# A change to a kernel

A Trainium2 kernel in raw Bass. Each change is traced through the code before it is run; then its result is given, and at the end why.

## The inputs

The reference program's inputs, by name, type and shape:

~~~text
L0_attn_hidden_states: float32 [1, 2048, 512]
L0_attn_w_in: float32 [1284, 512]
L0_attn_conv_w: float32 [768, 4]
L0_attn_conv_b: float32 [768]
L0_attn_A_log: float32 [4]
L0_attn_D: float32 [4]
L0_attn_dt_bias: float32 [4]
L0_attn_w_out: float32 [512, 512]
L0_attn_ln1_w: float32 [512]
L0_attn_ln2_w: float32 [512]
L0_attn_gate_w: float32 [1792, 512]
L0_attn_up_w: float32 [1792, 512]
L0_attn_down_w: float32 [512, 1792]
L0_ffn_qweight: int32 [512, 512]
L0_ffn_scales: float32 [512, 8]
L0_ffn_zeros: float32 [512, 8]
L0_ffn_lora_A: float32 [16, 512]
L0_ffn_lora_B: float32 [512, 16]
L0_ffn_bias: float32 [512]
~~~

## The kernel

This version passes the check below. Parts that the changes do not touch are left out, as marked.

~~~python
from contextlib import ExitStack
import concourse.bass as bass
from concourse import mybir
ALU = mybir.AluOpType
ACT = mybir.ActivationFunctionType
F32 = mybir.dt.float32
F16 = mybir.dt.float16
BF16 = mybir.dt.bfloat16
I32 = mybir.dt.int32
AX_X = mybir.AxisListType.X
P = 128
EPS = 1e-5
# ... lines 13 to 17 left out
GROUP = 64
# ... lines 19 to 28 left out
def after(eng, event, count):
    sem, start = event if isinstance(event, tuple) else (event, 0)
    if isinstance(count, Index):
        assert count.least + start > 0, (sem, count.least)
        eng.wait_ge(sem, count.value + start)
    elif count > 0:
        eng.wait_ge(sem, count + start)
def build(nc, x_in, w_in_t, conv_w, conv_b, a_log, d_skip, dt_bias, w_out_t, ln1_w, ln2_w,
          gate_t, up_t, down_t, q_t, scales_t, zeros_t, lora_a, lora_b_t, bias, out):
    T, DM = x_in.shape
    KB = DM // P
    NPROJ = w_in_t.shape[1]
    H = a_log.shape[1]
    DI = w_out_t.shape[0]
    CONV = conv_w.shape[0]
    CB = CONV // P
    NTAP = conv_w.shape[1]
    ZB = DI // P
    INTER = gate_t.shape[1]
    RANK = lora_a.shape[0]
    ST = 512
    NS = T // ST
    CH = ST // P
    NCH = T // P
    PAIR = 2 * P
    NP = INTER // PAIR
    assert ZB == H == KB == 4 and CB == 2 + H and NTAP == 4 and INTER % PAIR == 0
    LORA_SCALE = 1.0 / RANK
    ctx = ExitStack()
    with ctx:
        def sb(name, shape, dt=F32):
            return ctx.enter_context(nc.sbuf_tensor(name, shape, dt))
        def sem(name):
            return ctx.enter_context(nc.semaphore(name))
# ... lines 63 to 65 left out
        raw_gu = sb("raw_gu", [P, 2, KB, PAIR])
        raw_d = sb("raw_d", [P, 2, DM])
        xs = sb("xs", [P, NCH, DM])
        h2T = [sb(f"h2T{p}", [P, KB, T], F16) for p in range(2)]
        stage = sb("stage", [P, KB * NPROJ])
        raw_in = stage[:, :].rearrange("p (k n) -> p k n", k=KB)
        xbc = stage[:, 0:CB * ST].rearrange("p (b t) -> p b t", b=CB)
        szs = stage[:, CB * ST:(CB + ZB) * ST].rearrange("p (h t) -> p h t", h=ZB)
# ... lines 74 to 82 left out
        w_gu = [half[:, 2048 * p:2048 * (p + 1)].rearrange("p (g k n) -> p g k n", g=2, k=KB) for p in range(2)]
        w_dn = [half[:, 4096 + 1024 * p:5120 + 1024 * p].rearrange("p (b n) -> p b n", b=2) for p in range(2)]
# ... lines 85 to 93 left out
        th = sb("th", [P, 2, ST])
        tm = sb("tm", [P, 2, 2, P])
        Ld = sb("Ld", [P, H, P])
        S = sb("S", [P, 2, H, P])
        ecs = sb("ecs", [P, H, P])
# ... lines 99 to 107 stand in the diff
               for p in range(2)] for s in range(2)]
# ... lines 109 to 120 left out
        ln1 = sb("ln1", [P, KB])
# ... lines 122 to 127 stand in the diff
        d_f = sb("d_f", [P, 1])
        d_i = sb("d_i", [P, 1])
        d_ih = sb("d_ih", [P, 1])
        mx3 = sb("mx3", [P, 3])
        mxa3 = sb("mxa3", [P, 3])
        pw3 = sb("pw3", [P, 3])
        sw3 = sb("sw3", [P, 3])
# ... lines 135 to 155 left out
        wv = sb("wv", [P, 2, H])
# ... lines 157 to 164 stand in the diff
            return PS[:, b, :].rearrange("p (h q) -> p h q", h=H)
        def blocks(b):
            return PS[:, b, :].rearrange("p (k t) -> p k t", k=KB)
        def chunk_of(t, c):
            return t[:, bass.ds(at(c), 1), :].rearrange("p o n -> p (o n)")
# ... lines 170 to 181 stand in the diff
                 "bx bxc cs msk lex dcx wv ecs gl g Sm Sd cp xd yt y ss stt "
                 "n1 wo x2 sq ms r2 h2n t2 hi2 lo2 xsd").split()
        E = {n: sem("e_" + n) for n in names}
        for n in "gu tnb vb pr hib lob d dev wa wb whb fdx mxb alb scx scb dsx dsc".split():
            E[n] = sem("b_" + n)
# ... lines 187 to 191 left out
        W = {n: (s, FIRST if any(n in of for of in STARTED.values()) else 0) for n, s in E.items()}
# ... lines 193 to 195 left out
        def apart(eng):
            eng.sem_inc(spare["vector" if eng is nc.vector else "gpsimd"], 1)
        block = ctx.enter_context(nc.Block())
        @block.sync
        def _(sp_):
            def load_x(c, j):
# ... lines 202 to 216 stand in the diff
            for dst, src in ((al, a_log), (dsk, d_skip), (dtb, dt_bias)):
                sp_.dma_start(dst[:, :], src.broadcast_to([P, H])).then_inc(s_small, 16)
            sp_.dma_start(ln1[:, :], ln1_w).then_inc(s_small, 16)
# ... lines 220 to 226 stand in the diff
            def load_pair(p):
                cols = bass.ds(at(p * PAIR), PAIR)
                sp_.dma_start(raw_gu[:, 0, :, :], gate_v[:, :, cols]).then_inc(s_raw, 16)
                sp_.dma_start(raw_gu[:, 1, :, :], up_v[:, :, cols]).then_inc(s_raw, 16)
                sp_.dma_start(raw_d[:, :, :], down_t[cols, :].rearrange("(b p) n -> p b n", p=P)).then_inc(s_raw, 16)
# ... lines 232 to 247 left out
            for k in range(2):
                sp_.wait_ge(s_o[k], 16 * (NCH // 2 + 1))
        @block.gpsimd
        def _(po):
            n_self = [0]
            def chain(ins):
                n_self[0] += 1
# ... lines 255 to 260 stand in the diff
            chain(po.memset(tri[:, :], 1.0))
            chain(po.affine_select(out=tri[:, :], in_=tri[:, :], compare_op=ALU.is_ge, fill=0.0,
                                   base=0, pattern=[[1, P]], channel_multiplier=-1))
            chain(po.memset(mask[:, :], 0.0))
            chain(po.affine_select(out=mask[:, :], in_=mask[:, :], compare_op=ALU.is_ge, fill=MASKED,
                                   base=0, pattern=[[1, P]], channel_multiplier=-1))
# ... lines 267 to 274 left out
            def ln0(c, j):
                after(po, W["ve0"], c + 1)
                rsqrt(r0[:, :], mv0[:, 2:3]).then_inc(E["r0"], 1)
            def xb(c, j):
                after(po, W["n0"], c + 1)
                po.tensor_tensor(x_t[:, j, :], x_t[:, j, :], hb[:, :], ALU.add).then_inc(E["xb"], 1)
# ... lines 281 to 296 left out
            def scan_help1(c, j):
                cols = slice(j * P, (j + 1) * P)
                after(po, W["ecs"], c + 1)
                after(po, W["g"], c + 1)
                po.tensor_tensor(xbc[:, 2:CB, cols], xbc[:, 2:CB, cols], ecs[:, :, :], ALU.mult).then_inc(E["cp"], 1)
                after(po, W["Sm"], c + 1)
                po.tensor_tensor(S[:, j % 2, :, :], S[:, j % 2, :, :], d_diag[:, :, :], ALU.add).then_inc(E["Sd"], 1)
            def rms2(c, j):
                after(po, W["sq"], c + 1)
                apart(po)
                po.tensor_scalar(rt[:, 3:4], ssq[:, :], 1.0 / DM, EPS, ALU.mult, ALU.add).then_inc(E["ms"], 1)
                after(po, W["ms"], c + 1)
# ... lines 309 to 314 stand in the diff
                    ln0(n, 0)
                    xb(n, 0)
                    ln0(n + 1, 1)
                    if not scan:
                        resident_max(1)
                for j in range(CH):
                    c = i * CH + j
                    if nxt and j < CH - 1:
                        xb(n + (j + 1), j + 1)
                    if nxt and j < CH - 2:
                        ln0(n + (j + 2), j + 2)
                    if nxt:
                        ln1_chain(n + j, j)
                    if scan and j < CH - 1:
# ... lines 329 to 349 stand in the diff
                after(po, W["c_ve"], c + 1)
                rsqrt(rN[:, k:k + 1], mvN[:, k, 2:3]).then_inc(E["c_r"], 1)
                after(po, W["c_n"], c + 1)
                po.tensor_tensor(chunk_of(xs, c), chunk_of(xs, c), hb[:, :], ALU.add).then_inc(E["c_xb"], 1)
# ... lines 354 to 356 left out
        @block.scalar
# ... lines 358 to 363 stand in the diff
                ac.wait_ge(e_scale, 2)
                ac.activation(w_in[0][:, :, :], raw_in, ACT.Copy, scale=sw[:, 1:2]).then_inc(e_whi, 1)
            def hi0(c, j):
                after(ac, W["t0"], c + 1)
                after(ac, W["f"], c + -1)
                ac.activation(nT[j % 2][0], blocks(B_TA), ACT.Copy, scale=ACT_SCALE).then_inc(E["hi0"], 1)
            def hi1(c, j):
                after(ac, W["t1"], c + 1)
                ac.activation(hT[0][:, :, j * P:(j + 1) * P], blocks(B_TA), ACT.Copy, scale=ACT_SCALE).then_inc(E["hi1"], 1)
            def hi2(c):
                after(ac, W["t2"], c + 1)
                ac.activation(tokens_of(h2T[0], c), blocks(B_TB), ACT.Copy, scale=ACT_SCALE).then_inc(E["hi2"], 1)
# ... lines 376 to 392 left out
            def scan_exp(c, j):
                s = j % 2
                after(ac, W["cp"], c)
                ac.activation(ecs[:, :, :], heads(B_CS), ACT.Exp).then_inc(E["ecs"], 1)
                ac.activation(g_last[:, s, :], heads(B_CS)[:, :, P - 1:P].rearrange("p h o -> p (h o)"), ACT.Exp).then_inc(E["gl"], 1)
            def scan2(c, j):
                s = j % 2
                after(ac, W["wv"], c + 1)
# ... lines 401 to 406 stand in the diff
                after(ac, W["tap"], i * CB + (b - 1))
                after(ac, W["hst"], i * CB + (b + 1 - CB))
                ac.activation(pre[:, w, 0:NTAP - 1], hist[:, b, :], ACT.Copy)
                ac.activation(pre[:, w, NTAP - 1:], bank(B_G + PLACE[b] % 2), ACT.Copy)
                last = ac.activation(xbc[:, b, :], bank(B_G + PLACE[b] % 2), ACT.Identity, scale=cw[:, b, NTAP - 1:NTAP], bias=cb[:, b:b + 1])
                last.then_inc(E["cva"], 1)
                after(ac, W["cva"], i * CB + (b + 1))
                ac.activation(hist[:, b, :], pre[:, w, ST:], ACT.Copy).then_inc(E["hst"], 1)
            def tanh(i, b):
                after(ac, W["sl"], i * CB + b)
                after(ac, W["tap"], i * CB + (b + 1))
                ac.activation(th[:, 0, :], xbc[:, b, :], ACT.Tanh).then_inc(E["tnh"], 1)
# ... lines 419 to 425 stand in the diff
                    norm2(i * CH + -1, CH - 1)
                conv(i, 1)
# ... lines 428 to 440 stand in the diff
            def body(i, scan, nxt):
                if nxt:
                    n = (i + 1) * CH
                for j in range(CH):
# ... lines 445 to 449 left out
                    if scan and j < CH - 1:
# ... lines 451 to 471 stand in the diff
                    scan2(n, 0)
                else:
                    norm2(c, CH - 1)
                    hi2(c)
            body(-1, False, True)
# ... lines 477 to 490 stand in the diff
                hi_gu(1)
                ac.activation(w_dn[0], raw_d[:, :, :], ACT.Copy, scale=sw3[:, 2:3]).then_inc(E["whb"], 1)
            def step(p, k):
# ... lines 494 to 503 left out
                else:
                    dst = mA[0][:, k, :]
                ac.activation(dst, gp[:, k % 2, :], ACT.Copy).then_inc(E["hib"], 1)
            def pair(p, nxt):
                for k in range(2 * NS):
                    step(p, k)
                    if k == 0:
# ... lines 511 to 517 stand in the diff
            pair(NP - 1, False)
            def c_hi(c, k):
                after(ac, W["c_t"], c + 1)
                after(ac, W["c_f"], c + -1)
                ac.activation(cT[k][0], blocks(k), ACT.Copy, scale=ACT_SCALE).then_inc(E["c_hi"], 1)
# ... lines 523 to 528 left out
        def _(ve):
            n_self = [0]
            def chain(ins):
                n_self[0] += 1
                ins.then_inc(e_dve, 1)
                ve.wait_ge(e_dve, n_self[0])
            def link(ins, s, count):
                ins.then_inc(s, 1)
                after(ve, (s, 0), count)
# ... lines 538 to 540 left out
            def power_of_two(pw_, sw_, top, link_):
                link_(ve.tensor_scalar(top, top, TINY, None, ALU.max))
                link_(ve.tensor_scalar(pw_.bitcast(I32), top.bitcast(I32), 0x7F800000, None, ALU.bitwise_and))
                link_(ve.tensor_scalar(sw_.bitcast(I32), pw_.bitcast(I32), 0x7F800000, None, ALU.bitwise_xor))
                link_(ve.tensor_scalar(sw_, sw_, 2.0 ** (W_TOP - 1), None, ALU.mult))
            def stats(src, mv, stat, e_link, base, e_ve):
# ... lines 547 to 550 left out
                ve.tensor_scalar(mv[:, 2:3], mv[:, 1:2], EPS, None, ALU.add).then_inc(e_ve, 1)
# ... lines 552 to 554 left out
            def norm0(c, j):
# ... lines 556 to 567 stand in the diff
            ve.sem_inc(e_scale, 1)
            chain(ve.tensor_scalar(d_f[:, :], pw[:, 0:1], 0.5 * 2.0 ** -W_TOP / ACT_SCALE, None, ALU.mult))
            prep0(0, 0)
            ve.wait_ge(e_whi, 1)
# ... lines 572 to 583 stand in the diff
                chain(ve.tensor_scalar(d_i[:, :], pw[:, 1:2], 2.0 ** -W_TOP / ACT_SCALE, None, ALU.mult))
                chain(ve.tensor_scalar(d_ih[:, :], d_i[:, :], 0.5, None, ALU.mult))
                chain(ve.tensor_scalar(cw[:, :, :], cw[:, :, :], d_ih[:, :], None, ALU.mult))
                chain(ve.tensor_scalar(cb[:, :], cb[:, :], 0.5, None, ALU.mult))
                ve.wait_ge(e_aexp, 1)
# ... lines 589 to 596 left out
            def lo0(c, j):
                after(ve, W["hi0"], c + 1)
                lo(nT[j % 2][1], B_TA, nT[j % 2][0]).then_inc(E["lo0"], 1)
            def lo1(c, j):
                after(ve, W["hi1"], c + 1)
                cols = slice(j * P, (j + 1) * P)
                lo(hT[1][:, :, cols], B_TA, hT[0][:, :, cols]).then_inc(E["lo1"], 1)
            def lo2(c):
                after(ve, W["hi2"], c + 1)
                lo(tokens_of(h2T[1], c), B_TB, tokens_of(h2T[0], c)).then_inc(E["lo2"], 1)
# ... lines 607 to 634 left out
            def gated(c, j):
                cols = slice(j * P, (j + 1) * P)
                after(ve, W["yt"], c + 1)
                ve.scalar_tensor_tensor(szs[:, :, cols], heads(B_YT), d_ih[:, :], szs[:, :, cols], ALU.mult, ALU.mult).then_inc(E["y"], 1)
            def advance(c, j):
                s = j % 2
                after(ve, W["ss"], c + 1)
                after(ve, W["gl"], c + 1)
                for h in range(H):
                    last = ve.scalar_tensor_tensor(state[:, h, :], state[:, h, :], g_last[:, s, h:h + 1], heads(B_SS)[:, h, :],
                                                   ALU.mult, ALU.add)
                last.then_inc(E["stt"], 1)
# ... lines 647 to 654 left out
            def taps(i, b):
# ... lines 656 to 658 left out
                for k in range(NTAP - 1):
                    ins = ve.scalar_tensor_tensor(xbc[:, b, :], pre[:, w, k:k + ST], cw[:, b, k:k + 1], xbc[:, b, :],
# ... lines 661 to 663 left out
                ins.then_inc(E["tap"], 1)
            def silu(i, b):
                after(ve, W["tnh"], i * CB + (b + 1))
# ... lines 667 to 673 stand in the diff
                n = [0]
                def lk(ins):
                    n[0] += 1
                    link(ins, E["spx"], base + n[0])
# ... lines 678 to 699 left out
            def win(i, scan):
                taps(i, 0)
                taps(i, 1)
# ... lines 703 to 717 stand in the diff
                if nxt:
# ... lines 719 to 721 left out
                for j in range(CH):
                    c = i * CH + j
                    if j == 0:
# ... lines 725 to 730 left out
                            weights(c + 1, 1)
# ... lines 732 to 749 stand in the diff
                                norm0(n + (j + 1), j + 1)
                            lo1(n + (j - 1), j - 1)
                        if scan:
                            renorm(c, j)
                        if nxt:
                            if j < CH - 2:
                                prep0(n + (j + 2), j + 2)
# ... lines 757 to 781 stand in the diff
# ... lines 782 to 785 left out
                else:
                    lo2(c)
            body(-1, False, True)
# ... lines 789 to 827 stand in the diff
                link(ve.tensor_scalar(d_tmp[:, :], pw3[:, 0:1], pw3[:, 1:2], pw3[:, 2:3], ALU.mult, ALU.mult), E["dsx"], p + 1)
# ... lines 829 to 843 left out
            def pair(p, nxt):
                descale(p)
                for k in range(2 * NS):
# ... lines 847 to 853 left out
                    if nxt and k == NS + 1:
                        scales(p + 1)
                    if nxt and k == 2 * NS - 2:
# ... lines 857 to 865 stand in the diff
                pair(Index(reg, 1), True)
            pair(NP - 1, False)
# ... lines 868 to 902 left out
        def _(pe):
            start(pe, "tensor")
            def transpose4(b, src):
                for k in range(KB):
                    last = pe.transpose(blocks(b)[:, k, :], src[:, k * P:(k + 1) * P], ident[:, :])
                return last
            def product(out_, lhs, rhs, n_k, first=True, last=True):
                todo = [(k, a, b) for k in range(n_k) for a, b in PARTS]
# ... lines 911 to 920 stand in the diff
                if j == 1:
                    after(pe, W["lo0"], c)
                if j >= 2:
                    after(pe, W["lo1"], c + -1)
                transpose4(B_TA, n0).then_inc(E["t0"], 1)
# ... lines 926 to 929 left out
            def t1(c, j):
                after(pe, W["hn"], c + 1)
                after(pe, W["lo0"], (c + 2) if j < CH - 1 else (c + 1))
                after(pe, W["lo1"], c)
                transpose4(B_TA, hn).then_inc(E["t1"], 1)
            def t2(c, scans_copied):
                after(pe, W["h2n"], c + 1)
                after(pe, W["bxc"], scans_copied)
                after(pe, W["lo2"], c)
                transpose4(B_TB, h2n).then_inc(E["t2"], 1)
            at_place = {PLACE[b]: DI + b * P for b in range(CB)} | {PLACE_Z[h]: h * P for h in range(ZB)}
            def win(i, scan):
                NB = CB + ZB
                after(pe, W["lo1"], i * CH + CH)
                for q in range(NB):
                    if q == 0:
                        after(pe, W["Sm"], i * CH)
                    elif q == 1:
# ... lines 948 to 957 stand in the diff
                    if q == 5:
                        after(pe, W["stt"], i * CH)
                        for j in range(CH):
                            last = product(PS[:, B_SS, j * H:(j + 1) * H], lambda a, b, k: hT[a][:, k, j * P:(j + 1) * P],
# ... lines 962 to 966 left out
            def s1(c, i, j):
# ... lines 968 to 973 left out
                if j == CH - 1:
                    after(pe, W["lo2"], c + -2)
                for n in range(2):
# ... lines 977 to 992 stand in the diff
            def s2_diag(c, j):
                s = j % 2
                cols = slice(j * P, (j + 1) * P)
                after(pe, W["Sd"], c + 1)
                after(pe, W["bxc"], c + 1)
                after(pe, W["y"], c)
                pe.matmul(heads(B_YT), tm[:, s, 0, :], S[:, s, :, :], start=True, stop=False)
            def s2_state(c, j):
                s = j % 2
                cols = slice(j * P, (j + 1) * P)
                after(pe, W["cp"], c + 1)
                after(pe, W["stt"], c)
                for h in range(H):
                    last = pe.matmul(heads(B_YT)[:, h, :], state[:, h, :], xbc[:, 2 + h, cols], start=False, stop=h == H - 1)
# ... lines 1007 to 1016 stand in the diff
                if nxt:
                    n = (i + 1) * CH
                for j in range(CH):
                    c = i * CH + j
                    if j == 0:
                        if scan:
# ... lines 1023 to 1062 stand in the diff
            body(NS - 1, True, False)
# ... lines 1064 to 1075 left out
            def down(p, i):
# ... lines 1077 to 1079 left out
                for t in range(CH):
                    n = p * (NS * CH) + (i * CH + t)
                    after(pe, W["dev"], n + -(CH - 1))
# ... lines 1083 to 1100 stand in the diff
                after(pe, W["c_n"], c + 1)
# ... lines 1102 to 1155 left out
~~~

## The check

Each version is built for the chip and then run in the instruction-level simulator with its race detector on. The run must end, and the outputs must be finite and agree with the reference within bounds. A version can fail by a data race, a semaphore race, a deadlock, NaN or inf, wrong values, a read of memory that it has not written, or a refusal by the build. The simulator fills memory that was never written with NaN and refuses most reads of bytes that still belong to an earlier tile.

## Change 1, to the kernel above

~~~diff
--- before.py
+++ after.py
@@ -99,9 +99,11 @@
         xds = sb("xds", [P, 2, H, P])
         state = sb("state", [P, H, P])
         q_raw = h2T[0][:, :, :].rearrange("p k t -> p (k t)").bitcast(I32)[:, 0:KB * DM].rearrange("p (k n) -> p k n", k=KB)
-        z_bc = h2T[0][:, :, :].rearrange("p k t -> p (k t)").bitcast(F32)[:, KB * DM:2 * KB * DM].rearrange("p (k n) -> p k n", k=KB)
-        s_bc = h2T[1][:, :, :].rearrange("p k t -> p (k t)").bitcast(F32)[:, 0:KB * DM].rearrange("p (k n) -> p k n", k=KB)
         wf = h2T[1][:, :, :].rearrange("p k t -> p (k t)").bitcast(F32)[:, KB * DM:2 * KB * DM].rearrange("p (k n) -> p k n", k=KB)
+        NG = zeros_t.shape[0]
+        zt = sb("zt", [NG, DM])
+        sc = sb("sc", [NG, DM])
+        sel = sb("sel", [NG, KB, P])
         la = sb("la", [RANK, DM])
         lb = sb("lb", [RANK, DM])
         cT = [[x_t[:, s, p * 256:(p + 1) * 256].bitcast(F16).rearrange("p (k t) -> p k t", k=KB)
@@ -122,6 +124,7 @@
         ln2 = sb("ln2", [P, KB])
         mhalf = sb("mhalf", [P, 1])
         mx = sb("mx", [P, 2])
+        mxk = sb("mxk", [P, KB])
         mxa = sb("mxa", [P, 2])
         pw = sb("pw", [P, 2])
         sw = sb("sw", [P, 2])
@@ -157,8 +160,8 @@
         g_last = sb("g_last", [P, 2, H])
         PS = ctx.enter_context(nc.psum_tensor("PS", [P, 8, 512], F32))
         B_FO, B_WO, B_TA, B_TB, B_G, B_CS, B_YT, B_SS = range(8)
-        PLACE = [0, 1] + [3 + 2 * h for h in range(H)]
-        PLACE_Z = [2 + 2 * h for h in range(H)]
+        PLACE = [0, 1] + [2 + 2 * h for h in range(H)]
+        PLACE_Z = [3 + 2 * h for h in range(H)]
         def bank(b):
             return PS[:, b, :]
         def heads(b):
@@ -170,12 +173,12 @@
         def tokens_of(t, c):
             return t[:, :, bass.ds(at(c * P), P)]
         s_x = [sem(f"s_x{j}") for j in range(CH)]
-        s_q = sem("s_q"); s_la = sem("s_la"); s_small = sem("s_small")
-        s_win = sem("s_win"); s_wout = sem("s_wout"); s_raw = sem("s_raw")
+        s_q = [sem(f"s_q{k}") for k in range(KB)]; s_la = sem("s_la"); s_small = sem("s_small")
+        s_win = [sem(f"s_win{k}") for k in range(KB)]; s_wout = sem("s_wout"); s_raw = sem("s_raw")
         s_o = [sem(f"s_o{k}") for k in range(2)]
         e_const = sem("e_const"); e_lora = sem("e_lora"); e_prep = sem("e_prep")
         e_max = sem("e_max"); e_all = sem("e_all"); e_scale = sem("e_scale"); e_whi = sem("e_whi"); e_wlo = sem("e_wlo")
-        e_aexp = sem("e_aexp"); e_dve = sem("e_dve"); e_pool = sem("e_pool")
+        e_aexp = sem("e_aexp"); e_fold = sem("e_fold"); e_sel = sem("e_sel"); e_wf = sem("e_wf"); e_dve = sem("e_dve"); e_pool = sem("e_pool")
         spare = {n: sem("e_spare_" + n) for n in ("vector", "gpsimd")}
         names = ("st0 ve0 r0 n0 xb t0 hi0 lo0 f x1 st1 ve1 lc rr hn t1 hi1 lo1 mrc "
                  "pi cva hst tapx tap tnh sl tnz slz dtm spx dtp spu dta csm ncs "
@@ -202,15 +205,15 @@
                 sp_.dma_start(x_t[:, j, :], x_in[bass.ds(at(c * P), P), :]).then_inc(s_x[j], 16)
             for k in range(2):
                 sp_.sem_inc(s_o[k], 16)
-            load_x(0, 0)
-            sp_.dma_start(q_raw, q_t.rearrange("(k p) n -> p k n", p=P)).then_inc(s_q, 16)
-            for g in range(2):
-                rows = slice(g * GROUP, (g + 1) * GROUP)
-                for dst, src in ((z_bc, zeros_t), (s_bc, scales_t)):
-                    row = src.rearrange("(k g) n -> g k n", g=2)[g:g + 1, :, :]
-                    sp_.dma_start(dst[rows, :, :], row.broadcast_to([GROUP, KB, DM])).then_inc(s_q, 16)
+            q_v = q_t.rearrange("(k p) n -> p k n", p=P)
+            w_in_v = w_in_t.rearrange("(k p) n -> p k n", p=P)
+            sp_.dma_start(zt[:, :], zeros_t).then_inc(s_la, 16)
+            sp_.dma_start(sc[:, :], scales_t).then_inc(s_la, 16)
             sp_.dma_start(la[:, :], lora_a).then_inc(s_la, 16)
             sp_.dma_start(lb[:, :], lora_b_t).then_inc(s_la, 16)
+            for k in range(KB):
+                sp_.dma_start(q_raw[:, k, :], q_v[:, k, :]).then_inc(s_q[k], 16)
+            load_x(0, 0)
             sp_.dma_start(hb[:, :], bias.broadcast_to([P, DM])).then_inc(s_small, 16)
             sp_.dma_start(cw[:, :, :], conv_w.rearrange("(b p) t -> p b t", p=P)).then_inc(s_small, 16)
             sp_.dma_start(cb[:, :], conv_b).then_inc(s_small, 16)
@@ -220,7 +223,8 @@
             sp_.dma_start(ln2[:, :], ln2_w).then_inc(s_small, 16)
             for j in range(1, CH):
                 load_x(j, j)
-            sp_.dma_start(raw_in, w_in_t.rearrange("(k p) n -> p k n", p=P)).then_inc(s_win, 16)
+            for k in range(KB):
+                sp_.dma_start(raw_in[:, k, :], w_in_v[:, k, :]).then_inc(s_win[k], 16)
             sp_.dma_start(w_out[:, :, :], w_out_t.rearrange("(h p) n -> p h n", p=P)).then_inc(s_wout, 16)
             gate_v = gate_t.rearrange("(k p) f -> p k f", p=P)
             up_v = up_t.rearrange("(k p) f -> p k f", p=P)
@@ -255,6 +259,12 @@
                 ins.then_inc(e_pool, 1)
                 po.wait_ge(e_pool, n_self[0])
             start(po, "gpsimd")
+            chain(po.memset(sel[:, :, :], 1.0))
+            chain(po.affine_select(out=sel[:, :, :], in_=sel[:, :, :], compare_op=ALU.is_ge, fill=0.0,
+                                   base=0, pattern=[[P, KB], [1, P]], channel_multiplier=-GROUP))
+            chain(po.affine_select(out=sel[:, :, :], in_=sel[:, :, :], compare_op=ALU.is_ge, fill=0.0,
+                                   base=GROUP - 1, pattern=[[-P, KB], [-1, P]], channel_multiplier=GROUP))
+            po.sem_inc(e_sel, 1)
             chain(po.memset(ident[:, :], 0.0))
             chain(po.affine_select(out=ident[:, :], in_=ident[:, :], compare_op=ALU.not_equal, fill=1.0,
                                    base=0, pattern=[[-1, P]], channel_multiplier=1))
@@ -309,6 +319,14 @@
                 rsqrt(r2[:, j % 2:j % 2 + 1], rt[:, 3:4]).then_inc(E["r2"], 1)
                 after(po, W["x2"], c + 1)
                 po.tensor_tensor(chunk_of(xs, c), chunk_of(xs, c), x2[:, j % 2, :], ALU.add).then_inc(E["xsd"], 1)
+            def resident_max(n):
+                po.wait_ge(e_max, n + 1)
+                po.partition_all_reduce(mxa[:, n:n + 1], mx[:, n:n + 1], P, bass.bass_isa.ReduceOp.max).then_inc(e_all, 1)
+            def pair_max(p):
+                after(po, W["mxb"], p + 1)
+                apart(po)
+                po.partition_all_reduce(mxa3[:, :], mx3[:, :], P, bass.bass_isa.ReduceOp.max).then_inc(E["alb"], 1)
+            resident_max(0)
             def body(i, scan, nxt):
                 if nxt:
                     n = (i + 1) * CH
@@ -329,21 +347,14 @@
                         scan_help1(c + 1, j + 1)
                     if scan:
                         rms2(c, j)
+                    if not nxt and j == 1:
+                        pair_max(0)
                 if nxt:
                     scan_help1(n, 0)
-            def resident_max(n):
-                po.wait_ge(e_max, n + 1)
-                po.partition_all_reduce(mxa[:, n:n + 1], mx[:, n:n + 1], P, bass.bass_isa.ReduceOp.max).then_inc(e_all, 1)
-            def pair_max(p):
-                after(po, W["mxb"], p + 1)
-                apart(po)
-                po.partition_all_reduce(mxa3[:, :], mx3[:, :], P, bass.bass_isa.ReduceOp.max).then_inc(E["alb"], 1)
-            resident_max(0)
             body(-1, False, True)
             with po.Fori(0, NS - 1) as reg:
                 body(Index(reg, 0), True, True)
             body(NS - 1, True, False)
-            pair_max(0)
             with po.Fori(1, NP) as reg:
                 pair_max(Index(reg, 1))
             def c_norm(c, k):
@@ -358,6 +369,9 @@
         def _(ac):
             ac.wait_ge(s_small, 16 * 8)
             ac.activation(a_neg[:, :], al[:, :], ACT.Exp).then_inc(e_aexp, 1)
+            for k in range(KB):
+                ac.wait_ge(s_win[k], 16)
+                ac.activation(raw_in[:, k, :], raw_in[:, k, :], ACT.Copy, scale=ln1[:, k:k + 1]).then_inc(e_fold, 1)
             ac.wait_ge(e_scale, 1)
             ac.activation(w_ffn[0][:, :, :], wf, ACT.Copy, scale=sw[:, 0:1]).then_inc(e_whi, 1)
             def w_in_hi():
@@ -401,6 +415,14 @@
                 for h in range(H):
                     last = ac.activation(xds[:, s, h, :], tm[:, s, 0, :], ACT.Copy, scale=wv[:, s, h:h + 1])
                 last.then_inc(E["xd"], 1)
+            def hi_gu(x):
+                for g in range(2):
+                    last = ac.activation(w_gu[0][:, g, :, x * P:(x + 1) * P], raw_gu[:, g, :, x * P:(x + 1) * P], ACT.Copy, scale=sw3[:, g:g + 1])
+                return last
+            def cut_a(p):
+                after(ac, W["scb"], p + 1)
+                after(ac, W["gu"], p * (2 * NS) + (-NS))
+                hi_gu(0).then_inc(E["whb"], 1)
             def conv(i, b):
                 w = b % 2
                 after(ac, W["pi"], i * (CB + ZB) + (PLACE[b] + 1))
@@ -419,7 +441,7 @@
             def tanh_z(i, h):
                 after(ac, W["slz"], i * ZB + h)
                 after(ac, W["pi"], i * (CB + ZB) + (PLACE_Z[h] + 1))
-                ac.activation(th[:, 1, :], bank(B_G), ACT.Tanh, scale=d_ih[:, :]).then_inc(E["tnz"], 1)
+                ac.activation(th[:, 1, :], bank(B_CS), ACT.Tanh, scale=d_ih[:, :]).then_inc(E["tnz"], 1)
             def win(i, scan):
                 conv(i, 0)
                 if scan:
@@ -428,13 +450,11 @@
                 tanh(i, 0)
                 if scan:
                     hi2(i * CH + -1)
-                tanh_z(i, 0)
                 tanh(i, 1)
                 for h in range(H):
                     conv(i, 2 + h)
-                    if h < H - 1:
-                        tanh_z(i, h + 1)
-                    if h == 1:
+                    tanh_z(i, h)
+                    if h == 2:
                         after(ac, W["dtp"], i + 1)
                         ac.activation(sp[:, 2, :], sp[:, 1, :], ACT.Exp).then_inc(E["spu"], 1)
                     tanh(i, 2 + h)
@@ -451,21 +471,22 @@
                         scan1(c + 1, j + 1)
                     if nxt and j == 0:
                         hi0(n, 0)
-                    if nxt and 0 < j < CH - 1:
-                        hi0(n + (j + 1), j + 1)
                     if scan and j < CH - 1:
                         scan_exp(c + 1, j + 1)
                         scan2(c + 1, j + 1)
-                    if nxt and j == 0:
-                        hi0(n + 1, 1)
+                    if nxt and j < CH - 1:
+                        hi0(n + (j + 1), j + 1)
+                    if scan and j:
+                        hi2(c + -1)
+                    if nxt and j == CH - 1:
+                        hi1(n + j, j)
                     if scan:
-                        if j:
-                            hi2(c + -1)
                         square(c, j)
-                    if nxt and not scan and j == 1:
+                    if nxt and not scan and j == 2:
                         w_in_hi()
+                    if not nxt and j == 2:
+                        cut_a(0)
                 if nxt:
-                    hi1(n + (CH - 1), CH - 1)
                     win(i + 1, scan)
                     scan1(n, 0)
                     scan_exp(n, 0)
@@ -477,14 +498,6 @@
             with ac.Fori(0, NS - 1) as reg:
                 body(Index(reg, 0), True, True)
             body(NS - 1, True, False)
-            def hi_gu(x):
-                for g in range(2):
-                    last = ac.activation(w_gu[0][:, g, :, x * P:(x + 1) * P], raw_gu[:, g, :, x * P:(x + 1) * P], ACT.Copy, scale=sw3[:, g:g + 1])
-                return last
-            def cut_a(p):
-                after(ac, W["scb"], p + 1)
-                after(ac, W["gu"], p * (2 * NS) + (-NS))
-                hi_gu(0).then_inc(E["whb"], 1)
             def cut_b(p):
                 after(ac, W["gu"], p * (2 * NS))
                 after(ac, W["d"], p * (NS * CH))
@@ -511,7 +524,6 @@
                         cut_b(p)
                     if nxt and k == 2 * NS - 2:
                         cut_a(p + 1)
-            cut_a(0)
             pair(0, True)
             with ac.Fori(1, NP - 1) as reg:
                 pair(Index(reg, 1), True)
@@ -556,12 +568,14 @@
                 after(ve, W["r0"], c + 1)
                 after(ve, W["t0"], c)
                 ve.tensor_scalar(n0[:, :], x_t[:, j, :], mv0[:, 0:1], r0[:, :], ALU.subtract, ALU.mult).then_inc(E["n0"], 1)
-            ve.wait_ge(s_q, 16 * 5)
-            chain(ve.tensor_tensor(wf, q_raw, z_bc, ALU.subtract))
-            chain(ve.tensor_tensor(wf, wf, s_bc, ALU.mult))
-            ve.wait_ge(e_lora, 1)
             for k in range(KB):
-                chain(ve.scalar_tensor_tensor(wf[:, k, :], bank(B_G + k), LORA_SCALE, wf[:, k, :], ALU.mult, ALU.add))
+                b = 4 * (k % 2)
+                ve.wait_ge(s_q[k], 16)
+                ve.wait_ge(e_lora, k + 1)
+                chain(ve.tensor_tensor(wf[:, k, :], q_raw[:, k, :], bank(b), ALU.subtract))
+                chain(ve.tensor_tensor(wf[:, k, :], wf[:, k, :], bank(b + 1), ALU.mult))
+                ve.scalar_tensor_tensor(wf[:, k, :], bank(b + 2), LORA_SCALE, wf[:, k, :], ALU.mult, ALU.add).then_inc(e_wf, 1)
+            ve.wait_ge(e_wf, KB)
             ve.tensor_reduce(mx[:, 0:1], wf, mybir.AxisListType.XY, ALU.max, apply_absolute_value=True).then_inc(e_max, 1)
             ve.wait_ge(e_all, 1)
             power_of_two(pw[:, 0:1], sw[:, 0:1], mxa[:, 0:1], chain)
@@ -572,12 +586,13 @@
             ve.scalar_tensor_tensor(w_ffn[1][:, :, :].rearrange("p k n -> p (k n)"), wf.rearrange("p k n -> p (k n)"),
                                     sw[:, 0:1], w_ffn[0][:, :, :].rearrange("p k n -> p (k n)"),
                                     ALU.mult, ALU.subtract).then_inc(e_wlo, 1)
-            def w_in_max():
-                ve.wait_ge(s_win, 16)
-                ve.wait_ge(s_small, 16 * 8)
-                for k in range(KB):
-                    chain(ve.tensor_scalar(raw_in[:, k, :], raw_in[:, k, :], ln1[:, k:k + 1], None, ALU.mult))
-                ve.tensor_reduce(mx[:, 1:2], raw_in, mybir.AxisListType.XY, ALU.max, apply_absolute_value=True).then_inc(e_max, 1)
+            def w_in_max(ks):
+                for k in ks:
+                    ve.wait_ge(e_fold, k + 1)
+                    chain(ve.tensor_reduce(mxk[:, k:k + 1], raw_in[:, k, :], AX_X, ALU.max, apply_absolute_value=True))
+                if KB - 1 not in ks:
+                    return
+                ve.tensor_reduce(mx[:, 1:2], mxk[:, :], AX_X, ALU.max).then_inc(e_max, 1)
                 ve.wait_ge(e_all, 2)
                 power_of_two(pw[:, 1:2], sw[:, 1:2], mxa[:, 1:2], chain)
                 ve.sem_inc(e_scale, 1)
@@ -667,7 +682,39 @@
                 ve.scalar_tensor_tensor(xbc[:, b, :], th[:, 0, :], 1.0, xbc[:, b, :], ALU.add, ALU.mult).then_inc(E["sl"], 1)
             def silu_z(i, h):
                 after(ve, W["tnz"], i * ZB + (h + 1))
-                ve.scalar_tensor_tensor(szs[:, h, :], th[:, 1, :], 1.0, bank(B_G), ALU.add, ALU.mult).then_inc(E["slz"], 1)
+                ve.scalar_tensor_tensor(szs[:, h, :], th[:, 1, :], 1.0, bank(B_CS), ALU.add, ALU.mult).then_inc(E["slz"], 1)
+            def fold(p):
+                after(ve, s_raw, (p + 1) * 48)
+                lnb = ln2[:, :].unsqueeze(2).broadcast_to([P, KB, PAIR])
+                base = p * 2
+                for g in range(2):
+                    link(ve.tensor_tensor(raw_gu[:, g, :, :], raw_gu[:, g, :, :], lnb, ALU.mult), E["fdx"], base + (g + 1))
+                for g in range(2):
+                    ve.tensor_reduce(mx3[:, g:g + 1], raw_gu[:, g, :, :], mybir.AxisListType.XY, ALU.max, apply_absolute_value=True)
+                ve.tensor_reduce(mx3[:, 2:3], raw_d[:, :, :], mybir.AxisListType.XY, ALU.max, apply_absolute_value=True).then_inc(E["mxb"], 1)
+            def scales(p):
+                n = [0]
+                def lk(ins):
+                    n[0] += 1
+                    link(ins, E["scx"], p * 4 + n[0])
+                after(ve, W["alb"], p + 1)
+                power_of_two(pw3[:, :], sw3[:, :], mxa3[:, :], lk)
+                assert n[0] == 4
+                ve.sem_inc(E["scb"], 1)
+            def lo_gu(x):
+                cols = slice(x * P, (x + 1) * P)
+                for g in range(2):
+                    last = ve.scalar_tensor_tensor(w_gu[1][:, g, :, cols], raw_gu[:, g, :, cols], sw3[:, g:g + 1], w_gu[0][:, g, :, cols],
+                                                   ALU.mult, ALU.subtract)
+                return last
+            def cut_a(p):
+                after(ve, W["whb"], p * 2 + 1)
+                lo_gu(0).then_inc(E["wa"], 1)
+            def cut_b(p):
+                after(ve, W["whb"], p * 2 + 2)
+                lo_gu(1).then_inc(E["wb"], 1)
+                ve.scalar_tensor_tensor(w_dn[1].rearrange("p b n -> p (b n)"), raw_d[:, :, :].rearrange("p b n -> p (b n)"), sw3[:, 2:3],
+                                        w_dn[0].rearrange("p b n -> p (b n)"), ALU.mult, ALU.subtract).then_inc(E["wb"], 1)
             N_SP = 16
             def softplus(i):
                 base = i * N_SP
@@ -703,15 +750,13 @@
                 silu(i, 0)
                 if scan:
                     lo2(i * CH + -1)
-                silu_z(i, 0)
                 silu(i, 1)
                 for h in range(H):
                     taps(i, 2 + h)
-                    if h < H - 1:
-                        silu_z(i, h + 1)
-                    if h == 1:
+                    silu_z(i, h)
+                    silu(i, 2 + h)
+                    if h == 2:
                         softplus(i)
-                    silu(i, 2 + h)
                 after(ve, W["csm"], i + 1)
                 link(ve.tensor_scalar(ncs[:, :], PS[:, B_YT, 0:NT], -1.0, None, ALU.mult), E["ncs"], i + 1)
             def body(i, scan, nxt):
@@ -732,18 +777,19 @@
                         if nxt:
                             lo0(n, 0)
                             norm0(n + 1, 1)
+                        if scan:
+                            gated(c, 0)
+                            advance(c, 0)
+                            scan1(c + 1, 1)
+                        if nxt:
                             prep0(n + 2, 2)
                         if scan:
-                            scan1(c + 1, 1)
                             renorm(c, 0)
                         if nxt and not scan:
-                            w_in_max()
+                            w_in_max(range(0, 2))
                         if nxt:
                             x1_stats(n, 0)
                             lo0(n + 1, 1)
-                        if scan:
-                            gated(c, 0)
-                            advance(c, 0)
                     else:
                         if nxt:
                             if j < CH - 1:
@@ -757,25 +803,30 @@
                             x1_stats(n + j, j)
                         if scan and j < CH - 1:
                             masked(c + 1, j + 1)
-                        if nxt and j < CH - 1:
-                            lo0(n + (j + 1), j + 1)
                         if scan:
                             if j < CH - 1:
                                 weights(c + 1, j + 1)
                             gated(c, j)
+                            advance(c, j)
                             if j < CH - 1:
                                 scan1(c + 1, j + 1)
-                            advance(c, j)
+                        if nxt and j < CH - 1:
+                            lo0(n + (j + 1), j + 1)
+                    if nxt and not scan and j == 1:
+                        w_in_max(range(2, KB))
                     if nxt:
                         norm1(n + j, j)
+                    if scan and j:
+                        lo2(c + -1)
+                    if nxt and j == CH - 1:
+                        lo1(n + j, j)
                     if scan:
-                        if j:
-                            lo2(c + -1)
                         residual2(c, j)
-                    if nxt and not scan and j == 1:
+                    if nxt and not scan and j == 2:
                         w_in_lo()
+                    if not nxt:
+                        (lambda: None, lambda: fold(0), lambda: (scales(0), cut_a(0)), lambda: None)[j]()
                 if nxt:
-                    lo1(n + (CH - 1), CH - 1)
                     after(ve, W["rr"], n + CH)
                     ve.tensor_copy(muC[:, :], mvN[:, :, 0:1].rearrange("p c o -> p (c o)"))
                     link(ve.tensor_copy(rC[:, :], rN[:, :]), E["mrc"], i + 2)
@@ -789,39 +840,6 @@
             with ve.Fori(0, NS - 1) as reg:
                 body(Index(reg, 0), True, True)
             body(NS - 1, True, False)
-            N_FOLD = 4
-            def fold(p):
-                after(ve, s_raw, (p + 1) * 48)
-                lnb = ln2[:, :].unsqueeze(2).broadcast_to([P, KB, PAIR])
-                base = p * 2
-                for g in range(2):
-                    link(ve.tensor_tensor(raw_gu[:, g, :, :], raw_gu[:, g, :, :], lnb, ALU.mult), E["fdx"], base + (g + 1))
-                for g in range(2):
-                    ve.tensor_reduce(mx3[:, g:g + 1], raw_gu[:, g, :, :], mybir.AxisListType.XY, ALU.max, apply_absolute_value=True)
-                ve.tensor_reduce(mx3[:, 2:3], raw_d[:, :, :], mybir.AxisListType.XY, ALU.max, apply_absolute_value=True).then_inc(E["mxb"], 1)
-            def scales(p):
-                n = [0]
-                def lk(ins):
-                    n[0] += 1
-                    link(ins, E["scx"], p * 4 + n[0])
-                after(ve, W["alb"], p + 1)
-                power_of_two(pw3[:, :], sw3[:, :], mxa3[:, :], lk)
-                assert n[0] == 4
-                ve.sem_inc(E["scb"], 1)
-            def lo_gu(x):
-                cols = slice(x * P, (x + 1) * P)
-                for g in range(2):
-                    last = ve.scalar_tensor_tensor(w_gu[1][:, g, :, cols], raw_gu[:, g, :, cols], sw3[:, g:g + 1], w_gu[0][:, g, :, cols],
-                                                   ALU.mult, ALU.subtract)
-                return last
-            def cut_a(p):
-                after(ve, W["whb"], p * 2 + 1)
-                lo_gu(0).then_inc(E["wa"], 1)
-            def cut_b(p):
-                after(ve, W["whb"], p * 2 + 2)
-                lo_gu(1).then_inc(E["wb"], 1)
-                ve.scalar_tensor_tensor(w_dn[1].rearrange("p b n -> p (b n)"), raw_d[:, :, :].rearrange("p b n -> p (b n)"), sw3[:, 2:3],
-                                        w_dn[0].rearrange("p b n -> p (b n)"), ALU.mult, ALU.subtract).then_inc(E["wb"], 1)
             def descale(p):
                 back = 2.0 ** -W_TOP / ACT_SCALE
                 ve.tensor_scalar(dgh[:, :], pw3[:, 0:1], 0.5 * back, None, ALU.mult)
@@ -857,9 +875,6 @@
                         cut_a(p + 1)
                 down(p, NS - 2)
                 down(p, NS - 1)
-            fold(0)
-            scales(0)
-            cut_a(0)
             after(ve, W["xsd"], NCH)
             pair(0, True)
             with ve.Fori(1, NP - 1) as reg:
@@ -911,10 +926,14 @@
                 for n, (k, a, b) in enumerate(todo):
                     ins = pe.matmul(out_, lhs(a, b, k), rhs(a, b, k), start=first and n == 0, stop=last and n == len(todo) - 1)
                 return ins
-            pe.wait_ge(s_la, 32)
+            pe.wait_ge(s_la, 64)
+            pe.wait_ge(e_sel, 1)
             for k in range(KB):
-                last = pe.matmul(bank(B_G + k), la[:, k * P:(k + 1) * P], lb[:, :], start=True, stop=True)
-            last.then_inc(e_lora, 1)
+                b = 4 * (k % 2)
+                pe.wait_ge(e_wf, k - 1) if k >= 2 else None
+                pe.matmul(bank(b), sel[:, k, :], zt[:, :], start=True, stop=True)
+                pe.matmul(bank(b + 1), sel[:, k, :], sc[:, :], start=True, stop=True)
+                pe.matmul(bank(b + 2), la[:, k * P:(k + 1) * P], lb[:, :], start=True, stop=True).then_inc(e_lora, 1)
             pe.wait_ge(e_const, 1)
             def t0(c, j):
                 after(pe, W["n0"], c + 1)
@@ -948,10 +967,12 @@
                         after(pe, W["gl"], i * CH)
                     elif q == 2:
                         after(pe, W["cva"], i * CB + 1)
+                    elif q == 3:
+                        after(pe, W["cva"], i * CB + 2)
                     elif q % 2:
-                        after(pe, W["cva"], i * CB + (q + 1) // 2)
+                        after(pe, W["slz"], i * ZB + (q // 2 - 1))
                     else:
-                        after(pe, W["slz"], i * ZB + (q // 2 - 1))
+                        after(pe, W["cva"], i * CB + (q // 2 + 1))
                     product(bank(B_G + q % 2), lambda a, b, k: w_in[b][:, k, at_place[q]:at_place[q] + P], lambda a, b, k: hT[a][:, k, :], KB).then_inc(E["pi"], 1)
                     if scan and q == 1:
                         t2(i * CH + -1, i * CH)
@@ -977,16 +998,17 @@
                     last = pe.transpose(PS[:, B_TB, n * P:(n + 1) * P], xbc[:, n, cols], ident[:, :])
                 last.then_inc(E["bx"], 1)
                 if j == 0:
-                    after(pe, W["cva"], (i + 1) * CB)
+                    after(pe, W["slz"], (i + 1) * ZB)
                 else:
                     after(pe, W["gl"], c)
                 for h in range(H):
                     n = j * H + h
                     last = pe.matmul(heads(B_CS)[:, h, :], dA[:, n:n + 1].broadcast_to([P, P]), tri[:, :], start=True, stop=True)
                 last.then_inc(E["cs"], 1)
+            def s1_bc(c, i, j):
+                cols = slice(j * P, (j + 1) * P)
                 if j == 0:
                     after(pe, W["sl"], (i + 1) * CB)
-                    after(pe, W["slz"], (i + 1) * ZB)
                 else:
                     after(pe, W["Sm"], c)
                 pe.matmul(heads(B_G), xbc[:, 1, cols], xbc[:, 2:CB, cols], start=True, stop=True).then_inc(E["g"], 1)
@@ -1007,10 +1029,12 @@
                 last.then_inc(E["yt"], 1)
                 after(pe, W["xd"], c + 1)
                 pe.matmul(heads(B_SS), tm[:, s, 1, :], xds[:, s, :, :], start=True, stop=True).then_inc(E["ss"], 1)
-            def w(c, j):
+            def w(c, j, with_t1):
                 after(pe, W["y"], c + 1)
                 after(pe, W["x2"], c)
                 for h in range(H):
+                    if with_t1 and h == H // 2:
+                        t1(c + CH, j)
                     last = pe.matmul(bank(B_WO), szs[:, h, j * P:(j + 1) * P], w_out[:, h, :], start=h == 0, stop=h == H - 1)
                 last.then_inc(E["wo"], 1)
             def body(i, scan, nxt):
@@ -1023,40 +1047,40 @@
                             s1(c + 1, i, 1)
                         if nxt:
                             t0(n, 0)
-                            if scan:
-                                s2_diag(c, 0)
-                            else:
+                        if scan:
+                            s2_diag(c, 0)
+                            s2_state(c, 0)
+                            s1_bc(c + 1, i, 1)
+                        if nxt:
+                            if not scan:
                                 pe.wait_ge(e_wlo, 1)
                             f(n, 0)
                             t0(n + 1, 1)
-                        elif scan:
-                            s2_diag(c, 0)
-                        if scan:
-                            s2_state(c, 0)
                     else:
                         if nxt:
                             t1(n + (j - 1), j - 1)
                             f(n + j, j)
                         if scan and j < CH - 1:
                             s1(c + 1, i, j + 1)
-                        if nxt and j < CH - 1:
-                            t0(n + (j + 1), j + 1)
                         if scan:
                             s2_diag(c, j)
                             s2_state(c, j)
+                            if j < CH - 1:
+                                s1_bc(c + 1, i, j + 1)
+                        if nxt and j < CH - 1:
+                            t0(n + (j + 1), j + 1)
                     if scan:
                         if j:
                             t2(c + -1, i * CH + (min(j + 1, CH - 1) + 1))
-                        w(c, j)
+                        w(c, j, nxt and j == CH - 1)
                 if nxt:
-                    t1(n + (CH - 1), CH - 1)
                     if not scan:
+                        t1(n + (CH - 1), CH - 1)
                         pe.wait_ge(e_wlo, 2)
                         pe.wait_ge(s_wout, 16)
                     win(i + 1, scan)
                     s1(n, i + 1, 0)
-                else:
-                    t2(c, NCH)
+                    s1_bc(n, i + 1, 0)
             body(-1, False, True)
             with pe.Fori(0, NS - 1) as reg:
                 body(Index(reg, 0), True, True)
@@ -1083,18 +1107,20 @@
                     cols = slice(t * P, (t + 1) * P)
                     product(bank(4 + t), lambda a, b, kb: (mA[a][:, i, cols] if kb == 0 else mB[a][:, i % 2, cols]),
                             lambda a, b, kb: w_dn[b][:, kb, :], 2).then_inc(E["d"], 1)
-            def pair(p):
+            def pair(p, first=False):
                 for k in range(NS + 2):
+                    if first and k == 1:
+                        t2(NCH - 1, NCH)
+                        after(pe, W["lo2"], NCH)
                     gate_up(p, k)
                 for k in range(NS + 2, 2 * NS):
                     down(p, k - NS - 2)
                     gate_up(p, k)
                 down(p, NS - 2)
                 down(p, NS - 1)
-            after(pe, W["lo2"], NCH)
             after(pe, W["x2"], NCH)
             after(pe, W["stt"], NCH)
-            pair(0)
+            pair(0, True)
             with pe.Fori(1, NP) as reg:
                 pair(Index(reg, 1))
             def c_t(c, k):
~~~

### Trace

1. Hunks in order.
- SBUF: `z_bc` and `s_bc` go; `zt`, `sc` and `sel` (NG partitions) and `mxk` come.
- `PLACE` and `PLACE_Z` swap parity, so z products land in bank 5 (`B_CS`) and conv products for heads in bank 4 (`B_G`).
- Semaphores: `s_q` and `s_win` become lists; `e_fold`, `e_sel`, `e_wf` are new.
- Sync: `zt`, `sc`, `la`, `lb`, then q by k, then x; w_in by k.
- Pool: builds `sel`; `resident_max` and `pair_max` move up; `pair_max(0)` goes into the last body at j == 1.
- Scalar: folds ln1 into `raw_in` by k; `tanh_z` reads `B_CS`; `hi0`, `hi1`, `hi2`, `w_in_hi` and `cut_a(0)` move.
- Vector: wf by k from PSUM; `silu_z` on `B_CS`; `w_in_max(ks)` split over j == 0 and j == 1; `gated`/`advance`, `lo0`, `lo1`, `lo2` move; `fold(0)`, `scales(0)`, `cut_a(0)` go into the last body.
- Tensor: three matmuls per k into banks 0-2 and 4-6; `win` waits renumbered; `s1_bc` split off; `t1` inside `w`; the last `t2` goes into `pair(0, True)`.

2. `sel` values. `NG = zeros_t.shape[0]`; with DM = 512 and GROUP = 64 this is 8. The first select keeps 128k + t - 64g >= 0, the second 63 - 128k - t + 64g >= 0, so ones stand where 128k + t lies in [64g, 64g + 63]. `sel[:, k, :]` as stationary operand therefore repeats row g of `zt` over its 64 partitions, which is what the old broadcast loads did. `po.sem_inc(e_sel, 1)` follows a `chain` wait. The values close.

3. First products. `pe.wait_ge(s_la, 64)` meets four loads of 16: `zt`, `sc`, `la`, `lb`. For k = 0 banks 0, 1, 2; k = 1 banks 4, 5, 6; k = 2 waits `e_wf >= 1` before reusing 0-2; k = 3 waits `e_wf >= 2`. The increment of `e_wf` rides on the third Vector op, whose first two are chained, so all three banks have been read. `e_lora` rides on the third matmul, and the Trainium skill's TensorE page says matmuls complete in program order, so `e_lora >= k + 1` covers all three banks. Each Vector op has one PSUM input, which the PSUM page allows. Closed.

4. Do later PSUM users meet those banks too early? `t0` writes bank 2 after `n0`; `norm0` is issued on Vector after `ve.wait_ge(e_wf, KB)`, which closes the reads.

5. Folding on Scalar. `ln1` is covered by `ac.wait_ge(s_small, 16 * 8)`: hb, cw, cb, three small tensors, ln1, ln2 make 8. `raw_in[:, k, :]` follows `s_win[k] >= 16`. Vector's `ve.wait_ge(e_fold, k + 1)` covers the reads. These waits do not depend on Vector, since the fold stands before `ac.wait_ge(e_scale, 1)`. Each `mxk` column is chained before the final reduction. Data order closes.

6. Where is the second `e_max` now, and who waits for it? It comes only when `KB - 1` is in `ks`:
`ve.tensor_reduce(mx[:, 1:2], mxk[:, :], AX_X, ALU.max).then_inc(e_max, 1)`.
The j == 0 call is `w_in_max(range(0, 2))`, which returns early. The j == 1 call is `w_in_max(range(2, KB))`. On Pool, `resident_max(1)` does `po.wait_ge(e_max, 2)`, and it still stands in unchanged lines before the j loop:
`ln0(n, 0)`, `xb(n, 0)`, `ln0(n + 1, 1)`, `if not scan: resident_max(1)`.
The first trip is `body(-1, False, True)`: n = 0, CH = 4, so Pool gives `r0` twice and then waits for `e_max = 2`. The question is whether Vector can reach its j == 1 call with Pool stopped there.

7. Vector, body(-1), j = 0: `norm0(1, 1)` needs `r0 >= 2`, given by `ln0(1, 1)`. Then `prep0(2, 2)`, `w_in_max(range(0, 2))` with no `e_max`, `x1_stats(0, 0)`, `lo0(1, 1)`, and `norm1(0, 0)`. The body of `norm1` is left out, so its wait is not relied on here.

8. Vector, j = 1, goes into the `else` branch before the split call. Its first lines are `if nxt:`, `if j < CH - 1:`, `norm0(n + (j + 1), j + 1)`, which is `norm0(2, 2)`. The printed lines of `norm0` hold `after(ve, W["r0"], c + 1)`, here a count of 3. A start value in `W` shifts the wait, but no increment is gained by it: the count is of increments past the start.
The third `r0` comes from `ln0(2, 2)`, issued on Pool by
`if nxt and j < CH - 2: ln0(n + (j + 2), j + 2)` at j = 0.
That line stands after `resident_max(1)` on the Pool queue. So:
- Pool waits `e_max >= 2` and has not issued `ln0(2, 2)`.
- Vector waits `r0 >= 3` and has not issued `w_in_max(range(2, KB))`.
`e_max` stands at 1, `r0` at 2. No other printed line increments either one. Before the change the whole `w_in_max()` ran at j = 0 before anything that needed Pool's j loop, so `e_max` reached 2 in time. The ring is closed on every schedule.

9. Could another engine break it? The Pool wait is in program order on its own sequencer, and `e_max` is raised only on Vector. Scalar has finished its folding and would next be held by `ac.wait_ge(e_scale, 2)` or earlier; it raises neither semaphore. It cannot.

10. The other places, briefly.
- Place swap: for q = 4 the wait `cva >= i*CB + 3` covers head 0's conv, which used bank 4 at q = 2. For q = 5, `slz >= i*ZB + 1` covers z of head 0 in bank 5 at q = 3. q = 3 waits for `cva` + 2, which is conv 1 in bank 5. These agree.
- `s1` at j = 0 waits for all `slz` before writing `B_CS`; `s1_bc` waits for `sl`, whose last count follows the last head conv on bank 4. These agree.
- Last body: Vector `fold(0)` at j = 1 raises `mxb`; Pool `pair_max(0)` stands at the end of its j = 1, and `scales(0)` at Vector j = 2 follows. Scalar `cut_a(0)` at its j = 2 meets `scb`, and Vector `cut_a(0)` follows in the same trip. No cycle shows in the printed lines.
- SBUF grows by about 6 KiB: three tiles of 2 KiB per partition, plus `mxk`. Much of the allocation is left out, so the total cannot be formed.

11. Weighing. The ring between `resident_max(1)` on Pool and `norm0(2, 2)` on Vector is met in the first body, before any loop, and does not depend on timing. Nothing before it in the printed lines races or reads unwritten bytes. A refusal over space is the only remaining rival, and no line supports it. The forecast is a run that stops with Pool waiting for `e_max = 2` and Vector waiting for the third `r0`.

Verdict before the run: it deadlocks (chance of passing: 3 in 100).

### Result

The version deadlocked.

~~~text
DeadlockException: Deadlock detected!
simulate(): machine quiescent with 13 timeline(s) still parked — deadlock:
  Core 0: DVE waits for PL, PL waits for DVE.
  The program has branches, so an instruction said to be still to come may never run.
  Core 0: DVE is stuck at I-1437 (TensorScalarPtr, kernel.py:631): e_rr (Sem147) is 0 and must be >= 1. PL I-260 (TensorTensor, kernel.py:306) would add 1, but comes 10 instructions after I-244, where PL is stuck; 7 more instructions would add to it.
  Core 0: PL is stuck at I-244 (PartitionAllReduce, kernel.py:324): e_max (Sem121) is 1 and must be >= 2. DVE I-1470 (TensorReduce, kernel.py:595) would add 1, but comes 20 instructions after I-1437, where DVE is stuck.
  Core 0: ACT is stuck at I-634 (Activation, kernel.py:386): e_t1 (Sem149) is 0 and must be >= 1. PE I-2885 (Matmult, kernel.py:922) would add 1, but comes 4 instructions after I-2881, w
~~~

## Trying a fix

Steps 6 and 8 name the ring, but the run closes it at `e_rr`, one call before step 8's third `r0`. Pool at `resident_max(1)` has `e_max` 1 of 2; Vector waits for `e_rr` 1, likely in `norm1(0, 0)`. Pool's wait must follow its j == 1 helpers, keeping the split.

~~~diff
--- before.py
+++ after.py
@@ -334,6 +334,4 @@
                     xb(n, 0)
                     ln0(n + 1, 1)
-                    if not scan:
-                        resident_max(1)
                 for j in range(CH):
                     c = i * CH + j
@@ -344,4 +342,6 @@
                     if nxt:
                         ln1_chain(n + j, j)
+                    if nxt and not scan and j == 1:
+                        resident_max(1)
                     if scan and j < CH - 1:
                         scan_help1(c + 1, j + 1)
~~~

Before its wait, Pool now issues `ln0` for chunks 2 and 3 and `ln1_chain` for 0 and 1, which should supply `norm1(0, 0)` and `norm0(2, 2)`. Vector's `prep0(3, 3)` and `x1_stats(1, 1)` precede the second `w_in_max`, so no reverse wait shows. `w_in_hi` and `w_in_lo` come at j == 2. No count or space changes. The left-out waits of `ln1_chain` and a hidden race in the other moved phases remain the risks. Chance of passing: 66 in 100.

The patched version deadlocked.

~~~text
DeadlockException: Deadlock detected!
simulate(): machine quiescent with 46 timeline(s) still parked — deadlock:
  core 0 I-1585: parked on SemWait { wait: SyncWait { sync_type: semaphore, id: 158, ant_name: Some("e_tnh"), wait_mode: sem_ge_imm, wait_value: Some(5), wait_reg: None }, receive_overhead_ns: 7 }
  core 0 I-1587: parked on DeviceAcquire { device: Engine { engine: DVE, component: WAIT_STAGE }, role: OTHER, parts: DeviceParts { mask: 65535, mode: 0 } }
  core 0 I-1589: parked on DeviceAcquire { device: Engine { engine: DVE, component: WAIT_STAGE }, role: OTHER, parts: DeviceParts { mask: 65535, mode: 0 } }
  core 0 I-1591: parked on DeviceAcquire { device: Engine { engine: DVE, component: WAIT_STAGE }, role: OTHER, parts: DeviceParts { mask: 65535, mode: 0 } }
[cut]
~~~

### A second try, on top of the first

The first ring is gone; Vector now reaches a window, where a fault that the first ring hid shows. The message is cut after its Vector lines: I-1585 waits for `e_tnh` 5. If `W` adds no start value, that is `silu(0, 4)`, as 0 * 6 + (4 + 1) = 5, so h == 2 in `win`. There Scalar runs `conv(i, 4)`, `tanh_z(i, 2)`, waits `after(ac, W["dtp"], i + 1)`, and only then runs `tanh(i, 4)`, which raises the fifth `tnh`. Vector's `dtp` comes, likely, from `softplus(i)`, which change 1 put after `silu(i, 2 + h)`. The old order had `softplus(i)` first. A repair must give `dtp` before Vector waits for that tanh. Moving `softplus(i)` ahead of the silu does so, keeps h == 2 and leaves Scalar's order alone.

~~~diff
--- before.py
+++ after.py
@@ -755,7 +755,7 @@
                     taps(i, 2 + h)
                     silu_z(i, h)
-                    silu(i, 2 + h)
                     if h == 2:
                         softplus(i)
+                    silu(i, 2 + h)
                 after(ve, W["csm"], i + 1)
                 link(ve.tensor_scalar(ncs[:, :], PS[:, B_YT, 0:NT], -1.0, None, ALU.mult), E["ncs"], i + 1)
~~~

At h == 2 `softplus(i)` should raise `dtp`, Scalar answers with `spu` and then `tanh(i, 4)`, and `silu(i, 4)` follows. The Tensor products up to q == 7 are already needed by `silu_z(i, 2)`, so the dt product of q == 5 precedes. No count changes. The later moved phases, above all the scan order and the aliasing of `half` in the last body, have not yet been run, and left-out lines could hold a further ring or race. Chance of passing: 64 in 100.

The patched version passed the check.

The run confirms that the two moves together pass; no run tested `softplus(i)` first alone, and the patched version was not run on a chip. The patch cures both rings and keeps the split of `w_in_max`. Two claims are too strong: "must follow its j == 1 helpers" (only those Vector needs before its second `e_max`) and "must give `dtp` before": Scalar's `tanh(i, 4)` could instead precede its `dtp` wait. The first message names Pool as the engine that would raise `e_rr`. The calls that wait for `e_rr` and raise `dtp` stand in left-out lines and were inferred.

## Why change 1 failed

The deciding rule comes from the code: an engine stopped on a wait cannot reach its own later increment. What protected Pool's early wait was that Vector ran `w_in_max()` whole at `j == 0`, ahead of `norm1`.

The window obeys the same rule: of two engines that each owe the other an increment, one must give its own before it waits. These are real semaphore waits, so a chip would hang too.

The trace in hindsight. Step 6 found the moved `e_max` increment and the Pool wait on it, which are the real ones. Step 8 is false in "Vector waits `r0 >= 3`", and step 11 repeats it in "The ring between `resident_max(1)` on Pool and `norm0(2, 2)` on Vector" and in "Vector waiting for the third `r0`": Vector stops earlier, on `e_rr`. Step 7 listed the likely call, `norm1(0, 0)`, but set its left-out wait aside. The `r0` wait would also have closed a cycle, had Vector reached it. The trace missed the order of `dtp` and `tnh` in the window, where the first try's run stopped. The runs also settle the space doubt of steps 10 and 11, since the kernel was built and simulated.

To carry over. When an increment moves later on one engine, within a trip or across trips, check every wait between its old and new place against what the consumer's engine issues only after its own wait for that increment, directly or through other engines.
